# A change to a kernel

A Trainium2 kernel in Tile. Each change is traced through the code before it is run; then its result is given, and at the end why.

## The inputs

From the reference program:

~~~python
kernel_name = 'mk_xattn_ffn_d2_seqx_r4_0a30f8'
~~~

The reference program's inputs, by name, type and shape:

~~~text
x: float32 [16, 112, 256]
ctx_1024: float32 [16, 375, 256]
mask_BxS_bk1: bool [16, 112]
L0_xattn_Wq: float32 [256, 1024]
L0_xattn_Wk: float32 [256, 1024]
L0_xattn_Wv: float32 [256, 1024]
L0_xattn_Wo: float32 [1024, 256]
L0_xattn_bo: float32 [256]
L0_ffn_gate_w: float32 [2, 256]
L0_ffn_w1: float32 [2, 256, 1024]
L0_ffn_b1: float32 [2, 1024]
L0_ffn_w2: float32 [2, 1024, 256]
L0_ffn_b2: float32 [2, 256]
L0_ffn_sw1: float32 [256, 1024]
L0_ffn_sb1: float32 [1024]
L0_ffn_sw2: float32 [1024, 256]
L0_ffn_sb2: float32 [256]
L1_ffn_weight_int8: int8 [256, 256]
L1_ffn_weight_scale: float32 [256, 1]
L1_ffn_bias: float32 [256]
~~~

## The kernel

This version passes the check below.

~~~python
from contextlib import ExitStack
import concourse.bass as bass
import concourse.tile as tile
from concourse import bass_isa, mybir
from concourse._compat import with_exitstack
from concourse.masks import make_identity
F32 = mybir.dt.float32
I32 = mybir.dt.int32
BF16 = mybir.dt.bfloat16
I8 = mybir.dt.int8
U8 = mybir.dt.uint8
AF = mybir.ActivationFunctionType
ALU = mybir.AluOpType
AX = mybir.AxisListType
PSUM = bass.MemoryType.PSUM
P = 128
B, S, D = 16, 112, 256
SK = 375
KC, NKC = 125, 3
H, DH = 16, 64
INNER = H * DH
HID = 1024
DC = D // P
MC = INNER // P
FC = HID // P
GB = 2
NG = B // GB
GT = GB * S
EPS_LN = 1e-5
EPS_Q = 1e-5
NEG_BIG = 1e9
QSCALE = DH ** -0.5
ESCALE = D ** -0.5
ROUND = 1.5 * 2.0**23
UN = 4
UD = INNER // UN
WARM = 4
RSQRT_SEED = 0x5F3759DF
@with_exitstack
def tile_kernel(
    ctx: ExitStack,
    tc: tile.TileContext,
    x,
    ctx_in,
    mask_t,
    wq,
    wk,
    wv,
    wo,
    bo,
    gate_wt,
    w1,
    b1_t,
    w2,
    b2_t,
    sw1,
    sb1_t,
    sw2,
    sb2_t,
    wi8_t,
    wscale,
    bias,
    out,
):
    nc = tc.nc
    ctx.enter_context(tc.manual_schedule(engines={mybir.EngineType.PE}))
    wpool = ctx.enter_context(tc.tile_pool(name="weights", bufs=1))
    const = ctx.enter_context(tc.tile_pool(name="const", bufs=1))
    ctxp = ctx.enter_context(tc.tile_pool(name="ctx", bufs=6))
    tmp = ctx.enter_context(tc.tile_pool(name="tmp", bufs=2))
    small = ctx.enter_context(tc.tile_pool(name="small", bufs=4))
    first_att = ExitStack()
    awpool = first_att.enter_context(tc.tile_pool(name="att_weights", bufs=1))
    act = first_att.enter_context(tc.tile_pool(name="act", bufs=2))
    ps_sc = ctx.enter_context(tc.tile_pool(name="ps_sc", bufs=2, space=PSUM))
    ps_pp = ctx.enter_context(tc.tile_pool(name="ps_pp", bufs=1, space=PSUM))
    ps_pa = ctx.enter_context(tc.tile_pool(name="ps_pa", bufs=1, space=PSUM))
    ps_gen = ctx.enter_context(tc.tile_pool(name="ps_gen", bufs=2, space=PSUM))
    def gen(name):
        return ps_gen.tile([P, 512], F32, tag="gen", name=name)
    def turned(name):
        return ps_pp.tile([P, 512], F32, tag="pp", name=name)
    xall = const.tile([S, B, D], F32, tag="x", name="x")
    xs = [xall[:, b, :] for b in range(B)]
    ctx_nat = {}
    def load_ctx(b, again=False):
        t = ctxp.tile([KC, NKC, D], F32, tag="ctx_nat", name=f"ctx{b}_{int(again)}", bufs=3)
        nc.sync.dma_start(out=t, in_=ctx_in[b].rearrange("(c p) d -> p c d", p=KC))
        ctx_nat[b] = t
    def weight(src, name, dma, parts=1, pool=wpool):
        rows, cols = src.shape
        t = pool.tile([P, rows // P, cols], F32, tag=name, name=name)
        view = src.rearrange("(c p) n -> p c n", p=P)
        step = cols // parts
        for i in range(parts):
            sl = slice(i * step, (i + 1) * step)
            dma.dma_start(out=t[:, :, sl], in_=view[:, :, sl])
        return t
    t = ctxp.tile([KC, NKC, D], F32, tag="ctx_nat", name="ctx0_0", bufs=3)
    view = ctx_in[0].rearrange("(c p) d -> p c d", p=KC)
    nc.sync.dma_start(out=t[:S], in_=view[:S])
    nc.scalar.dma_start(out=xall[:, 0:2, :], in_=x[0:2].rearrange("b s d -> s b d"))
    nc.sync.dma_start(out=t[S:], in_=view[S:])
    ctx_nat[0] = t
    first_w = {
        n: awpool.tile([P, DC, INNER], F32, tag=n, name=n) for n in ("wk", "wq", "wv")
    }
    for k in range(UN):
        sl = slice(k * UD, (k + 1) * UD)
        for n, src, dma in (("wk", wk, nc.sync), ("wq", wq, nc.scalar), ("wv", wv, nc.sync)):
            dma.dma_start(
                out=first_w[n][:, :, sl], in_=src.rearrange("(c p) n -> p c n", p=P)[:, :, sl]
            )
        if k == 1:
            load_ctx(1)
    wk_sb, wq_sb, wv_sb = (first_w[n] for n in ("wk", "wq", "wv"))
    idle = tmp.tile([P, SK], F32, tag="e", name="idle", bufs=2)
    nc.vector.memset(idle, 0.0)
    pi = gen("pi")
    for _ in range(WARM):
        nc.tensor.matmul(pi[:, :SK], idle[:, :P], idle, start=True, stop=True)
    ident = const.tile([P, P], F32, tag="ident", name="ident")
    make_identity(nc, ident)
    ident16 = const.tile([P, P], BF16, tag="ident16", name="ident16")
    nc.vector.tensor_copy(ident16, ident)
    ones = const.tile([1, P], F32, tag="ones", name="ones")
    nc.vector.memset(ones, 1.0)
    def row_to_all(src, name):
        t = const.tile([S, D], F32, tag=name, name=name)
        nc.gpsimd.dma_start(out=t, in_=src.partition_broadcast(S))
        return t
    def small_const(src, name, dtype=F32):
        t = const.tile(list(src.shape), dtype, tag=name, name=name)
        nc.gpsimd.dma_start(out=t, in_=src)
        return t
    nc.sync.dma_start(out=xall[:, 2:4, :], in_=x[2:4].rearrange("b s d -> s b d"))
    bo_bc = row_to_all(bo, "bo")
    gw_sb = small_const(gate_wt, "gate")
    b1_sb = small_const(b1_t, "b1")
    sb1_sb = small_const(sb1_t, "sb1")
    b2_sb = small_const(b2_t, "b2")
    sb2_sb = small_const(sb2_t, "sb2")
    mask_sb = small_const(mask_t, "mask", I32)
    ws_bc = row_to_all(wscale, "wscale")
    bias_bc = row_to_all(bias, "bias")
    wi8_sb = tmp.tile([P, DC, D // 4], I32, tag="m1", name="wi8")
    nc.gpsimd.dma_start(out=wi8_sb, in_=wi8_t.rearrange("(c p) n -> p c n", p=P))
    wo_sb = weight(wo, "wo", nc.sync, 1, awpool)
    nc.sync.dma_start(out=xall[:, 4:, :], in_=x[4:].rearrange("b s d -> s b d"))
    sw1_sb = weight(sw1, "sw1", nc.sync)
    sw2_sb = weight(sw2, "sw2", nc.sync)
    w1_sb = [None, None]
    w2_sb = [None, None]
    for e in (1, 0):
        w1_sb[e] = weight(w1[e], f"w1_{e}", nc.sync)
        w2_sb[e] = weight(w2[e], f"w2_{e}", nc.sync)
    b2sum = const.tile([P, DC], F32, tag="b2sum", name="b2sum")
    nc.vector.tensor_tensor(b2sum, b2_sb[:, 0, :], b2_sb[:, 1, :], ALU.add)
    nc.vector.tensor_tensor(b2sum, b2sum, sb2_sb, ALU.add)
    negb = const.tile([S, B], F32, tag="negb", name="negb")
    nc.vector.tensor_scalar(negb, mask_sb.bitcast(U8), 1.0, NEG_BIG, ALU.subtract, ALU.mult)
    wi_sb = const.tile([P, DC, D], BF16, tag="wi", name="wi")
    nc.vector.tensor_copy(wi_sb, wi8_sb.bitcast(I8))
    def rsqrt(v, n, name):
        y = small.tile([S, n], F32, tag=f"rs_y{n}", name=f"y_{name}")
        t = small.tile([S, n], F32, tag=f"rs_t{n}", name=f"t_{name}")
        nc.vector.tensor_scalar(
            y.bitcast(I32), v.bitcast(I32), 1, None, ALU.logical_shift_right
        )
        nc.vector.tensor_scalar(
            y.bitcast(I32), y.bitcast(I32), -1.0, float(RSQRT_SEED), ALU.mult, ALU.add
        )
        for _ in range(3):
            nc.vector.tensor_tensor(t, y, y, ALU.mult)
            nc.vector.scalar_tensor_tensor(t, t, -0.5, v, ALU.mult, ALU.mult)
            nc.vector.scalar_tensor_tensor(y, t, 1.5, y, ALU.add, ALU.mult)
        return y
    def stats(bs, name):
        n = len(bs)
        mv = small.tile([S, n, 2], F32, tag=f"mv{n}", name=f"mv_{name}")
        for i, b in enumerate(bs):
            st = small.tile([S, 6], F32, tag="bn", name=f"bn_{name}_{i}")
            nc.vector.bn_stats(st, xs[b])
            nc.vector.bn_aggr(mv[:, i, :], st)
        v = small.tile([S, n], F32, tag=f"var{n}", name=f"var_{name}")
        nc.vector.tensor_scalar(v, mv[:, :, 1], EPS_LN, None, ALU.add)
        return mv, rsqrt(v, n, name)
    def normalize(b, mv, rstd, i, name):
        xn = tmp.tile([S, D], F32, tag="xn", name=f"xn_{name}_{b}", bufs=4)
        nc.vector.tensor_scalar(
            xn, xs[b], mv[:, i, 0:1], rstd[:, i : i + 1], ALU.subtract, ALU.mult
        )
        return xn
    def transposed(dst, src, name):
        pt = gen(f"pt_{name}")
        for c in range(DC):
            nc.tensor.transpose(
                pt[:, c * S : (c + 1) * S], src[:, c * P : (c + 1) * P], ident[:S, :S]
            )
        nc.scalar.copy(dst, pt[:, : DC * S].rearrange("p (c s) -> p c s", c=DC))
    ctxT, kT, vv, qT, xT0 = {}, {}, {}, {}, {}
    def ctxT_part(b, dc):
        if dc == 0:
            ctxT[b] = ctxp.tile([P, DC, SK], F32, tag="ctxT", name=f"ctxT{b}")
        pt = gen(f"pc_{b}_{dc}")
        for c in range(NKC):
            nc.tensor.transpose(
                pt[:, c * KC : (c + 1) * KC],
                ctx_nat[b][:, c, dc * P : (dc + 1) * P],
                ident[:KC, :KC],
            )
        nc.vector.tensor_copy(ctxT[b][:, dc, :], pt[:, :SK])
    def make_kT(b, m):
        pk = gen(f"pk_{b}_{m}")
        for dc in range(DC):
            nc.tensor.matmul(
                pk[:, :SK],
                wk_sb[:, dc, m * P : (m + 1) * P],
                ctxT[b][:, dc, :],
                start=(dc == 0),
                stop=(dc == DC - 1),
            )
        t = act.tile([P, SK], F32, tag="kT", name=f"kT_{b}_{m}", bufs=4)
        nc.scalar.copy(t, pk[:, :SK])
        kT[b, m] = t
    def make_v(b, k, cs):
        if cs[0] == 0:
            vv[b, k] = act.tile([KC, NKC, UD], F32, tag="v", name=f"v_{b}_{k}", bufs=2)
        pv = gen(f"pv_{b}_{k}_{cs[0]}")
        for n, c in enumerate(cs):
            for dc in range(DC):
                nc.tensor.matmul(
                    pv[:KC, n * UD : (n + 1) * UD],
                    ctxT[b][:, dc, c * KC : (c + 1) * KC],
                    wv_sb[:, dc, k * UD : (k + 1) * UD],
                    start=(dc == 0),
                    stop=(dc == DC - 1),
                )
        n = len(cs)
        nc.vector.tensor_copy(
            vv[b, k][:, cs[0] : cs[0] + n, :],
            pv[:KC, : n * UD].rearrange("p (c n) -> p c n", c=n),
        )
    norm0 = {}
    def q_norm(g):
        bs = range(g * GB, (g + 1) * GB)
        mv, rstd = stats(bs, f"l0_{g}")
        norm0[g] = [normalize(b, mv, rstd, i, "l0") for i, b in enumerate(bs)]
        for b in bs:
            nc.gpsimd.tensor_tensor(xs[b], xs[b], bo_bc, ALU.add)
    def q_turn(g, i):
        if i == 0:
            xT0[g] = act.tile([P, DC, GT], F32, tag="xT0", name=f"xT0_{g}", bufs=1)
        transposed(xT0[g][:, :, i * S : (i + 1) * S], norm0[g][i], f"x0_{g}_{i}")
    def make_q(g, m):
        pq = gen(f"pq_{g}_{m}")
        for dc in range(DC):
            nc.tensor.matmul(
                pq[:, :GT],
                wq_sb[:, dc, m * P : (m + 1) * P],
                xT0[g][:, dc, :],
                start=(dc == 0),
                stop=(dc == DC - 1),
            )
        t = act.tile([P, GT], F32, tag="qT", name=f"qT_{g}_{m}", bufs=MC + 2)
        if m % 2:
            nc.vector.tensor_scalar(t, pq[:, :GT], QSCALE, None, ALU.mult)
        else:
            nc.scalar.mul(t, pq[:, :GT], QSCALE)
        qT[g, m] = t
    probs, pTs, oT = {}, {}, {}
    def scores(u):
        b, k = divmod(u, UN)
        g, i = divmod(b, GB)
        tiles = []
        for j2 in range(2):
            m = 2 * k + j2
            sc = ps_sc.tile([P, 2, 512], F32, tag="sc", name=f"sc_{b}_{m}")
            for j in range(2):
                r = slice(j * DH, (j + 1) * DH)
                nc.tensor.matmul(
                    sc[:S, j, :SK],
                    qT[g, m][r, i * S : (i + 1) * S],
                    kT[b, m][r, :],
                    start=True,
                    stop=True,
                )
            tiles.append(sc)
        out_ps = []
        for j2, sc in enumerate(tiles):
            m = 2 * k + j2
            nmax = small.tile([S, 2], F32, tag="nmax", name=f"nmax_{b}_{m}")
            nc.vector.tensor_reduce(nmax, sc[:S, :, :SK], AX.X, ALU.max, negate=True)
            den = small.tile([S, 2], F32, tag="den", name=f"den_{b}_{m}")
            ps = []
            for j in range(2):
                p = act.tile([S, SK], F32, tag="p", name=f"p_{b}_{m}_{j}", bufs=6)
                nc.scalar.activation(
                    p, sc[:S, j, :SK], AF.Exp, bias=nmax[:, j : j + 1], accum_out=den[:, j : j + 1]
                )
                ps.append(p)
            rden = small.tile([S, 2], F32, tag="rden", name=f"rden_{b}_{m}")
            nc.vector.reciprocal(rden, den)
            for j in range(2):
                nc.gpsimd.tensor_scalar(ps[j], ps[j], rden[:, j : j + 1], None, ALU.mult)
            out_ps += ps
        probs[u] = out_ps
    def probs_T(p, name, on_act, pool, tag, bufs):
        pt = turned(f"pp_{name}")
        for c in range(NKC):
            nc.tensor.transpose(
                pt[:KC, c * S : (c + 1) * S], p[:, c * KC : (c + 1) * KC], ident[:S, :S]
            )
        t = pool.tile([KC, NKC * S], F32, tag=tag, name=f"pT_{name}", bufs=bufs)
        if on_act:
            nc.scalar.copy(t, pt[:KC, : NKC * S])
        else:
            nc.vector.tensor_copy(t, pt[:KC, : NKC * S])
        return t
    def unit_T(u, h):
        b, k = divmod(u, UN)
        pTs[u, h] = probs_T(probs[u][h], f"{b}_{k}_{h}", h % 2 == 0, act, "pT", 8)
    def weighted(u):
        b, k = divmod(u, UN)
        if k == 0:
            oT[b] = act.tile([P, MC, S], F32, tag="oT", name=f"oT_{b}")
        pa = ps_pa.tile([P, 512], F32, tag="pa", name=f"pa_{b}_{k}")
        for j2 in range(2):
            for c in range(NKC):
                for j in range(2):
                    h = 2 * j2 + j
                    nc.tensor.matmul(
                        pa[j * DH : (j + 1) * DH, j2 * S : (j2 + 1) * S],
                        vv[b, k][:, c, h * DH : (h + 1) * DH],
                        pTs[u, h][:, c * S : (c + 1) * S],
                        start=(c == 0),
                        stop=(c == NKC - 1),
                    )
        nc.vector.tensor_copy(
            oT[b][:, 2 * k : 2 * k + 2, :],
            pa[:, : 2 * S].rearrange("p (c s) -> p c s", c=2),
        )
    ffn_in, norm1 = {}, {}
    def attention_out(b):
        po = gen(f"po_{b}")
        for m in range(MC):
            nc.tensor.matmul(
                po[:S, :D], oT[b][:, m, :], wo_sb[:, m, :], start=(m == 0), stop=(m == MC - 1)
            )
        nc.vector.tensor_tensor(xs[b], po[:S, :D], xs[b], ALU.add)
        mv, rstd = stats([b], f"l1_{b}")
        norm1[b] = normalize(b, mv, rstd, 0, "l1")
    def ffn_turn(b):
        g, i = divmod(b, GB)
        if i == 0:
            ffn_in[g] = [
                tmp.tile([P, DC, GT], F32, tag=f"ffn_x{k}", name=f"ffn_x{k}_{g}") for k in range(2)
            ]
        xT, m1T = ffn_in[g]
        sl = slice(i * S, (i + 1) * S)
        xn = norm1[b]
        transposed(xT[:, :, sl], xn, f"x1_{b}")
    def gate(b):
        g, i = divmod(b, GB)
        xT, m1T = ffn_in[g]
        sl = slice(i * S, (i + 1) * S)
        xn = norm1[b]
        pg = gen(f"pg_{b}")
        for dc in range(DC):
            nc.tensor.matmul(
                pg[:S, :2], xT[:, dc, sl], gw_sb[:, dc, :], start=(dc == 0), stop=(dc == DC - 1)
            )
        gs = small.tile([S, 2], F32, tag="gs", name=f"gs_{b}")
        nc.vector.tensor_copy(gs, pg[:S, :2])
        second = small.tile([S, 1], F32, tag="second", name=f"second_{b}")
        nc.vector.tensor_tensor(second, gs[:, 1:2], gs[:, 0:1], ALU.is_gt)
        m1 = tmp.tile([S, D], F32, tag="m1", name=f"m1_{b}")
        nc.gpsimd.tensor_scalar(m1, xn, second, None, ALU.mult)
        norm1[b] = m1
    def ffn_turn_masked(b):
        g, i = divmod(b, GB)
        transposed(ffn_in[g][1][:, :, i * S : (i + 1) * S], norm1[b], f"m1_{b}")
    class Experts:
        def __init__(self, g):
            self.g, self.n, self.before = g, 0, None
            self.acc = None
            xT, m1T = ffn_in[g]
            self.steps = []
            for k, (src, wa, ba, wb) in enumerate(
                (
                    (xT, sw1_sb, sb1_sb, sw2_sb),
                    (m1T, w1_sb[1], b1_sb[:, 1, :], w2_sb[1]),
                    (xT, w1_sb[0], b1_sb[:, 0, :], w2_sb[0]),
                )
            ):
                self.steps += [(k, f, src, wa, ba, wb) for f in range(FC)]
        def second_layer(self, n, hT):
            _, f, _, _, _, wb = self.steps[n]
            for dc in range(DC):
                nc.tensor.matmul(
                    self.acc[:, dc, :GT],
                    wb[:, f, dc * P : (dc + 1) * P],
                    hT,
                    start=(n == 0),
                    stop=(n == len(self.steps) - 1),
                )
        def run(self, count):
            g = self.g
            if self.acc is None:
                self.acc = ps_sc.tile([P, 2, 512], F32, tag="sc", name=f"acc_{g}")
            for _ in range(count):
                n = self.n
                if n == len(self.steps):
                    return
                k, f, src, wa, ba, wb = self.steps[n]
                if k == 2 and f == 0:
                    xT, m1T = ffn_in[g]
                    nc.gpsimd.tensor_tensor(xT, xT, m1T, ALU.subtract)
                ph = gen(f"ph_{g}_{n}")
                for dc in range(DC):
                    nc.tensor.matmul(
                        ph[:, :GT],
                        wa[:, dc, f * P : (f + 1) * P],
                        src[:, dc, :],
                        start=(dc == 0),
                        stop=(dc == DC - 1),
                    )
                hT = tmp.tile([P, GT], F32, tag="hT", name=f"hT_{g}_{n}", bufs=3)
                if n % 2:
                    nc.vector.tensor_scalar(hT, ph[:, :GT], ba[:, f : f + 1], 0.0, ALU.add, ALU.max)
                else:
                    nc.scalar.activation(hT, ph[:, :GT], AF.Relu, bias=ba[:, f : f + 1])
                if self.before is not None:
                    self.second_layer(n - 1, self.before)
                self.before = hT
                self.n += 1
        def end(self):
            g = self.g
            self.second_layer(len(self.steps) - 1, self.before)
            yT = []
            for dc in range(DC):
                t = tmp.tile([P, GT], F32, tag="hT", name=f"yT_{g}_{dc}", bufs=3)
                nc.scalar.activation(t, self.acc[:, dc, :GT], AF.Identity, bias=b2sum[:, dc : dc + 1])
                yT.append(t)
            self.yT = yT
        def add(self):
            g, yT = self.g, self.yT
            for i in range(GB):
                b = g * GB + i
                py = gen(f"py_{b}")
                for dc in range(DC):
                    nc.tensor.transpose(
                        py[:S, dc * P : (dc + 1) * P], yT[dc][:, i * S : (i + 1) * S], ident
                    )
                nc.vector.tensor_tensor(xs[b], py[:S, :D], xs[b], ALU.add)
            mv, rstd = stats(range(g * GB, (g + 1) * GB), f"l2_{g}")
            for i in range(GB):
                norm2[g * GB + i] = normalize(g * GB + i, mv, rstd, i, "l2")
    norm2, xT2, es, rdens, aT = {}, {}, {}, {}, {}
    def second_1(b):
        xT2[b] = tmp.tile([P, DC, S], F32, tag="xT2", name=f"xT2_{b}")
        transposed(xT2[b], norm2[b], f"x2_{b}")
    def second_2(b):
        pe = gen(f"pe_{b}")
        for dc in range(DC):
            nc.tensor.matmul(
                pe[:S, :SK], xT2[b][:, dc, :], ctxT[b][:, dc, :], start=(dc == 0), stop=(dc == DC - 1)
            )
        e = tmp.tile([S, SK], F32, tag="e", name=f"e_{b}", bufs=2)
        nc.vector.tensor_scalar(e, pe[:S, :SK], ESCALE, negb[:, b : b + 1], ALU.mult, ALU.add)
        nmax = small.tile([S, 1], F32, tag="nmax2", name=f"nmax2_{b}")
        nc.vector.tensor_reduce(nmax, e, AX.X, ALU.max, negate=True)
        den = small.tile([S, 1], F32, tag="den2", name=f"den2_{b}")
        nc.scalar.activation(e, e, AF.Exp, bias=nmax, accum_out=den)
        rdens[b] = small.tile([S, 1], F32, tag="rden2", name=f"rden2_{b}")
        nc.vector.reciprocal(rdens[b], den)
        es[b] = e
    def second_3(b):
        aT[b] = probs_T(es[b], f"l2_{b}", b % 2 == 0, tmp, "aT", 2)
    def second_4(b):
        pa = gen(f"pa2_{b}")
        for c in range(NKC):
            nc.tensor.matmul(
                pa[:S, :D],
                aT[b][:, c * S : (c + 1) * S],
                ctx_nat[b][:, c, :],
                start=(c == 0),
                stop=(c == NKC - 1),
            )
        nc.vector.scalar_tensor_tensor(xs[b], pa[:S, :D], rdens[b], xs[b], ALU.mult, ALU.add)
    amax = const.tile([S, B], F32, tag="amax", name="amax")
    x3T = []
    def third(bs):
        mv, rstd = stats(bs, f"l3_{bs[0]}")
        for i, b in enumerate(bs):
            xn = normalize(b, mv, rstd, i, "l3")
            nc.vector.tensor_reduce(
                amax[:, b : b + 1], xn, AX.X, ALU.max, apply_absolute_value=True
            )
            nc.gpsimd.tensor_tensor(xs[b], xs[b], bias_bc, ALU.add)
            transposed(x3T[0][:, b, :, :], xn, f"x3_{b}")
    NU = B * UN
    extra = [[] for _ in range(NU + 8)]
    middle = [[] for _ in range(NU + 8)]
    def at(u, f, *a):
        extra[u].append((f, a))
    def mid(u, f, *a):
        middle[u].append((f, a))
    for b in range(B):
        u0 = b * UN
        if b + 1 < B:
            at(u0, ctxT_part, b + 1, 0)
            at(u0 + 1, ctxT_part, b + 1, 1)
        if b + 2 < B:
            at(u0 + 2, load_ctx, b + 2)
        at(u0 + UN + 1, attention_out, b)
        mid(u0 + UN + 2, ffn_turn, b)
        at(u0 + UN + 2, gate, b)
        mid(u0 + UN + 3, ffn_turn_masked, b)
    GU = GB * UN
    for g in range(NG - 1):
        at(g * GU, q_norm, g + 1)
        for i in range(GB):
            at(g * GU + 2 + i, q_turn, g + 1, i)
        for k in range(UN):
            for m in (2 * k, 2 * k + 1):
                at((g + 1) * GU - UN + k, make_q, g + 1, m)
    for k in range(1, UN):
        for m in (2 * k, 2 * k + 1):
            mid(k - 1, make_q, 0, m)
    experts = {}
    def block(g):
        experts[g] = Experts(g)
        experts[g].run(len(experts[g].steps))
        experts[g].end()
    def experts_add(g):
        experts[g].add()
    for g in range(NG - 2):
        u = (g + 1) * GU + UN - 1
        at(u, block, g)
        for i in range(GB):
            at(u, load_ctx, g * GB + i, True)
        mid(u + 1, experts_add, g)
        for i in range(GB):
            b = g * GB + i
            mid(u + 2 + i, second_1, b)
            at(u + 2 + i, second_2, b)
            mid(u + 3 + i, second_3, b)
            at(u + 3 + i, second_4, b)
    q_norm(0)
    for dc in range(DC):
        ctxT_part(0, dc)
    make_kT(0, 0)
    make_kT(0, 1)
    for i in range(GB):
        q_turn(0, i)
    for m in range(2):
        make_q(0, m)
    def unit(u, work=None):
        if u >= 2 and u - 2 < NU:
            weighted(u - 2)
        if u < NU:
            scores(u)
        nb, nk = divmod(u + 1, UN)
        vb, vk = divmod(u - 1, UN)
        has_k = u + 1 < NU
        has_p = 0 <= u - 1 < NU
        if has_p:
            unit_T(u - 1, 0)
        if has_k:
            make_kT(nb, 2 * nk)
        if has_p:
            unit_T(u - 1, 1)
            make_v(vb, vk, (0, 1))
        for f, a in middle[u]:
            f(*a)
        if work:
            work()
        if has_p:
            unit_T(u - 1, 2)
        if has_k:
            make_kT(nb, 2 * nk + 1)
        if has_p:
            unit_T(u - 1, 3)
            make_v(vb, vk, (2,))
        for f, a in extra[u]:
            f(*a)
    g6, g7 = NG - 2, NG - 1
    for i in range(GB):
        at(NU - 3, load_ctx, g6 * GB + i, True)
    for u in range(NU):
        unit(u)
    first = Experts(g6)
    for u in range(NU, NU + UN):
        unit(u, lambda: first.run(3))
        first.run(3)
    first.end()
    for i in range(GB):
        load_ctx(g7 * GB + i, True)
    first_att.close()
    fin = ctx.enter_context(tc.tile_pool(name="final", bufs=1))
    x3T.append(fin.tile([P, B, DC, S], F32, tag="x3T", name="x3T"))
    last = Experts(g7)
    b0 = g6 * GB
    early = list(range(0, B - 2 * GB))
    work = [
        lambda: third(early[0:4]),
        lambda: (third(early[4:8]), second_1(b0)),
        lambda: (second_2(b0), second_1(b0 + 1)),
        lambda: (second_2(b0 + 1), third(early[8:12])),
        lambda: (second_3(b0), second_3(b0 + 1)),
        lambda: (second_4(b0), second_4(b0 + 1)),
        lambda: third([b0, b0 + 1]),
    ]
    for n in range(8):
        last.run(3)
        if n == 0:
            first.add()
        if n < len(work):
            work[n]()
    last.end()
    last.add()
    b1 = g7 * GB
    for f in (second_1, second_2, second_3, second_4):
        for i in range(GB):
            f(b1 + i)
    third([b1, b1 + 1])
    amax1 = const.tile([S, 1], F32, tag="amax1", name="amax1")
    nc.vector.tensor_reduce(amax1, amax, AX.X, ALU.max)
    pm = gen("pm")
    nc.tensor.transpose(pm[:1, :S], amax1, ident[:S, :S])
    top = const.tile([1, 1], F32, tag="top", name="top")
    nc.vector.tensor_reduce(top, pm[:1, :S], AX.X, ALU.max)
    pb = gen("pb")
    nc.tensor.matmul(pb[:, :1], ones, top, start=True, stop=True)
    xscale = const.tile([P, 1], F32, tag="xscale", name="xscale")
    nc.vector.tensor_scalar(xscale, pb[:, :1], 1.0 / 127.0, EPS_Q, ALU.mult, ALU.max)
    rscale = const.tile([P, 1], F32, tag="rscale", name="rscale")
    nc.vector.reciprocal(rscale, xscale)
    wsx = fin.tile([S, 2, D], F32, tag="wsx", name="wsx")
    for j in range(2):
        nc.gpsimd.tensor_scalar(wsx[:, j, :], ws_bc, xscale[:S, :], None, ALU.mult)
    for pair in range(B // 2):
        t = x3T[0][:, 2 * pair : 2 * pair + 2, :, :]
        nc.vector.tensor_scalar(t, t, rscale, 127.0, ALU.mult, ALU.min)
        nc.vector.tensor_scalar(t, t, -128.0, ROUND, ALU.max, ALU.add)
        xi = fin.tile([P, 2, DC, S], BF16, tag="xi", name=f"xi_{pair}", bufs=3)
        nc.scalar.add(xi, t, -ROUND)
        pf = gen(f"pf_{pair}")
        for j in range(2):
            for c in range(DC):
                nc.tensor.matmul(
                    pf[:S, j * D : (j + 1) * D],
                    xi[:, j, c, :],
                    wi_sb[:, c, :],
                    start=(c == 0),
                    stop=(c == DC - 1),
                )
        y = fin.tile([S, 2, D], F32, tag="y", name=f"y_{pair}", bufs=3)
        nc.vector.tensor_tensor(
            y, pf[:S, : 2 * D].rearrange("p (j d) -> p j d", j=2), wsx, ALU.mult
        )
        nc.gpsimd.tensor_tensor(y, y, xall[:, 2 * pair : 2 * pair + 2, :], ALU.add)
        nc.sync.dma_start(
            out=out[2 * pair : 2 * pair + 2].rearrange("b s d -> s b d"), in_=y
        )
def kernel(**inputs):
    import numpy as np
    import concourse.bacc as bacc
    from concourse.bass_utils import run_bass_kernel_spmd
    def columns(a, lead):
        a = a.reshape(*lead, -1, P)
        return np.moveaxis(a, -1, 0)
    a = {k: np.asarray(v) for k, v in inputs.items()}
    laid = {
        "x": a["x"],
        "ctx": a["ctx_1024"],
        "mask_t": a["mask_BxS_bk1"].T,
        "wq": a["L0_xattn_Wq"],
        "wk": a["L0_xattn_Wk"],
        "wv": a["L0_xattn_Wv"],
        "wo": a["L0_xattn_Wo"],
        "bo": a["L0_xattn_bo"],
        "gate_wt": columns(a["L0_ffn_gate_w"], (2,)).transpose(0, 2, 1),
        "w1": a["L0_ffn_w1"],
        "b1_t": columns(a["L0_ffn_b1"], (2,)),
        "w2": a["L0_ffn_w2"],
        "b2_t": columns(a["L0_ffn_b2"], (2,)),
        "sw1": a["L0_ffn_sw1"],
        "sb1_t": columns(a["L0_ffn_sb1"], ()),
        "sw2": a["L0_ffn_sw2"],
        "sb2_t": columns(a["L0_ffn_sb2"], ()),
        "wi8_t": a["L1_ffn_weight_int8"].T,
        "wscale": a["L1_ffn_weight_scale"].reshape(-1),
        "bias": a["L1_ffn_bias"],
    }
    nc = bacc.Bacc("TRN2", target_bir_lowering=False, num_devices=1)
    arrays, args = {}, []
    for name, v in laid.items():
        v = np.ascontiguousarray(v)
        if v.dtype.itemsize == 1:
            v = v.view(np.int32)
        arrays[f"in_{name}"] = v
        args.append(
            nc.dram_tensor(f"in_{name}", v.shape, mybir.dt.from_np(v.dtype), kind="ExternalInput").ap()
        )
    out = nc.dram_tensor("out_0", (B, S, D), F32, kind="ExternalOutput").ap()
    with tile.TileContext(nc) as tc:
        tile_kernel(tc, *args, out)
    r = run_bass_kernel_spmd(nc, [arrays], core_ids=[0])
    return r.results[0]["out_0"]
~~~

## The check

Each version is built for the chip and then run in the instruction-level simulator with its race detector on. The run must end, and the outputs must be finite and agree with the reference within bounds. A version can fail by a data race, a semaphore race, a deadlock, NaN or inf, wrong values, a read of memory that it has not written, or a refusal by the build. The simulator fills memory that was never written with NaN and refuses most reads of bytes that still belong to an earlier tile. Tile gives a tile its slot at its first write; tiles of one tag take their slots in the order in which the code first writes them, while other ready work may be reordered; a deadlock over slots is found when the kernel is built. The race detector takes semaphore waits and drains, with what follows from them, as order. Queue order serves between TensorE's matmuls and transposes, except in the row-tile case below; on another engine it does not order a compute instruction's write after an earlier compute instruction's read, whatever the distance. It also counts as data races, when nothing orders them, two engines on one PSUM bank and 32-partition quadrant, reads included; two matmuls from different row tiles of one tiling mode into one bank and quadrant; and two Pool instructions in which different Q7 cores both read or both write the same 16 partitions, the cores being counted from each operand's start partition. A wait on an engine's compute instruction covers its earlier compute instructions. Most reads of SBUF or PSUM bytes last written under another tensor's name are refused, padding included.

## Change 1, to the kernel above

~~~diff
--- before.py
+++ after.py
@@ -63,7 +63,7 @@
     out,
 ):
     nc = tc.nc
-    ctx.enter_context(tc.manual_schedule(engines={mybir.EngineType.PE}))
+    ctx.enter_context(tc.manual_schedule())
     wpool = ctx.enter_context(tc.tile_pool(name="weights", bufs=1))
     const = ctx.enter_context(tc.tile_pool(name="const", bufs=1))
     ctxp = ctx.enter_context(tc.tile_pool(name="ctx", bufs=6))
@@ -98,10 +98,13 @@
         return t
     t = ctxp.tile([KC, NKC, D], F32, tag="ctx_nat", name="ctx0_0", bufs=3)
     view = ctx_in[0].rearrange("(c p) d -> p c d", p=KC)
-    nc.sync.dma_start(out=t[:S], in_=view[:S])
-    nc.scalar.dma_start(out=xall[:, 0:2, :], in_=x[0:2].rearrange("b s d -> s b d"))
+    nc.scalar.dma_start(out=t[:S], in_=view[:S])
+    nc.sync.dma_start(out=xall[:, 0:2, :], in_=x[0:2].rearrange("b s d -> s b d"))
     nc.sync.dma_start(out=t[S:], in_=view[S:])
     ctx_nat[0] = t
+    ones = const.tile([1, P], F32, tag="ones", name="ones")
+    nc.vector.memset(ones, 1.0)
+    nc.scalar.activation(ones[:, 0:1], ones[:, 1:2], AF.Identity)
     first_w = {
         n: awpool.tile([P, DC, INNER], F32, tag=n, name=n) for n in ("wk", "wq", "wv")
     }
@@ -114,6 +117,16 @@
         if k == 1:
             load_ctx(1)
     wk_sb, wq_sb, wv_sb = (first_w[n] for n in ("wk", "wq", "wv"))
+    nc.sync.dma_start(out=xall[:, 2:4, :], in_=x[2:4].rearrange("b s d -> s b d"))
+    wo_sb = weight(wo, "wo", nc.sync, 1, awpool)
+    nc.sync.dma_start(out=xall[:, 4:, :], in_=x[4:].rearrange("b s d -> s b d"))
+    sw1_sb = weight(sw1, "sw1", nc.sync)
+    sw2_sb = weight(sw2, "sw2", nc.sync)
+    w1_sb = [None, None]
+    w2_sb = [None, None]
+    for e in (1, 0):
+        w1_sb[e] = weight(w1[e], f"w1_{e}", nc.sync)
+        w2_sb[e] = weight(w2[e], f"w2_{e}", nc.sync)
     idle = tmp.tile([P, SK], F32, tag="e", name="idle", bufs=2)
     nc.vector.memset(idle, 0.0)
     pi = gen("pi")
@@ -121,10 +134,6 @@
         nc.tensor.matmul(pi[:, :SK], idle[:, :P], idle, start=True, stop=True)
     ident = const.tile([P, P], F32, tag="ident", name="ident")
     make_identity(nc, ident)
-    ident16 = const.tile([P, P], BF16, tag="ident16", name="ident16")
-    nc.vector.tensor_copy(ident16, ident)
-    ones = const.tile([1, P], F32, tag="ones", name="ones")
-    nc.vector.memset(ones, 1.0)
     def row_to_all(src, name):
         t = const.tile([S, D], F32, tag=name, name=name)
         nc.gpsimd.dma_start(out=t, in_=src.partition_broadcast(S))
@@ -133,7 +142,6 @@
         t = const.tile(list(src.shape), dtype, tag=name, name=name)
         nc.gpsimd.dma_start(out=t, in_=src)
         return t
-    nc.sync.dma_start(out=xall[:, 2:4, :], in_=x[2:4].rearrange("b s d -> s b d"))
     bo_bc = row_to_all(bo, "bo")
     gw_sb = small_const(gate_wt, "gate")
     b1_sb = small_const(b1_t, "b1")
@@ -145,22 +153,14 @@
     bias_bc = row_to_all(bias, "bias")
     wi8_sb = tmp.tile([P, DC, D // 4], I32, tag="m1", name="wi8")
     nc.gpsimd.dma_start(out=wi8_sb, in_=wi8_t.rearrange("(c p) n -> p c n", p=P))
-    wo_sb = weight(wo, "wo", nc.sync, 1, awpool)
-    nc.sync.dma_start(out=xall[:, 4:, :], in_=x[4:].rearrange("b s d -> s b d"))
-    sw1_sb = weight(sw1, "sw1", nc.sync)
-    sw2_sb = weight(sw2, "sw2", nc.sync)
-    w1_sb = [None, None]
-    w2_sb = [None, None]
-    for e in (1, 0):
-        w1_sb[e] = weight(w1[e], f"w1_{e}", nc.sync)
-        w2_sb[e] = weight(w2[e], f"w2_{e}", nc.sync)
     b2sum = const.tile([P, DC], F32, tag="b2sum", name="b2sum")
-    nc.vector.tensor_tensor(b2sum, b2_sb[:, 0, :], b2_sb[:, 1, :], ALU.add)
-    nc.vector.tensor_tensor(b2sum, b2sum, sb2_sb, ALU.add)
     negb = const.tile([S, B], F32, tag="negb", name="negb")
-    nc.vector.tensor_scalar(negb, mask_sb.bitcast(U8), 1.0, NEG_BIG, ALU.subtract, ALU.mult)
     wi_sb = const.tile([P, DC, D], BF16, tag="wi", name="wi")
-    nc.vector.tensor_copy(wi_sb, wi8_sb.bitcast(I8))
+    def late_constants():
+        nc.vector.tensor_tensor(b2sum, b2_sb[:, 0, :], b2_sb[:, 1, :], ALU.add)
+        nc.vector.tensor_tensor(b2sum, b2sum, sb2_sb, ALU.add)
+        nc.vector.tensor_scalar(negb, mask_sb.bitcast(U8), 1.0, NEG_BIG, ALU.subtract, ALU.mult)
+        nc.vector.tensor_copy(wi_sb, wi8_sb.bitcast(I8))
     def rsqrt(v, n, name):
         y = small.tile([S, n], F32, tag=f"rs_y{n}", name=f"y_{name}")
         t = small.tile([S, n], F32, tag=f"rs_t{n}", name=f"t_{name}")
@@ -170,9 +170,14 @@
         nc.vector.tensor_scalar(
             y.bitcast(I32), y.bitcast(I32), -1.0, float(RSQRT_SEED), ALU.mult, ALU.add
         )
+        w = small.tile([S, n], F32, tag=f"rs_w{n}", name=f"w_{name}")
+        nc.vector.tensor_scalar(w, v, -0.5, None, ALU.mult)
         for _ in range(3):
-            nc.vector.tensor_tensor(t, y, y, ALU.mult)
-            nc.vector.scalar_tensor_tensor(t, t, -0.5, v, ALU.mult, ALU.mult)
+            if n == 1:
+                nc.vector.scalar_tensor_tensor(t, y, w, y, ALU.mult, ALU.mult)
+            else:
+                nc.vector.tensor_tensor(t, y, y, ALU.mult)
+                nc.vector.tensor_tensor(t, t, w, ALU.mult)
             nc.vector.scalar_tensor_tensor(y, t, 1.5, y, ALU.add, ALU.mult)
         return y
     def stats(bs, name):
@@ -209,7 +214,10 @@
                 ctx_nat[b][:, c, dc * P : (dc + 1) * P],
                 ident[:KC, :KC],
             )
-        nc.vector.tensor_copy(ctxT[b][:, dc, :], pt[:, :SK])
+        if b == 0:
+            nc.scalar.copy(ctxT[b][:, dc, :], pt[:, :SK])
+        else:
+            nc.vector.tensor_copy(ctxT[b][:, dc, :], pt[:, :SK])
     def make_kT(b, m):
         pk = gen(f"pk_{b}_{m}")
         for dc in range(DC):
@@ -269,10 +277,10 @@
             nc.scalar.mul(t, pq[:, :GT], QSCALE)
         qT[g, m] = t
     probs, pTs, oT = {}, {}, {}
+    soft = {}
     def scores(u):
         b, k = divmod(u, UN)
         g, i = divmod(b, GB)
-        tiles = []
         for j2 in range(2):
             m = 2 * k + j2
             sc = ps_sc.tile([P, 2, 512], F32, tag="sc", name=f"sc_{b}_{m}")
@@ -285,26 +293,27 @@
                     start=True,
                     stop=True,
                 )
-            tiles.append(sc)
-        out_ps = []
-        for j2, sc in enumerate(tiles):
-            m = 2 * k + j2
             nmax = small.tile([S, 2], F32, tag="nmax", name=f"nmax_{b}_{m}")
             nc.vector.tensor_reduce(nmax, sc[:S, :, :SK], AX.X, ALU.max, negate=True)
-            den = small.tile([S, 2], F32, tag="den", name=f"den_{b}_{m}")
-            ps = []
-            for j in range(2):
-                p = act.tile([S, SK], F32, tag="p", name=f"p_{b}_{m}_{j}", bufs=6)
-                nc.scalar.activation(
-                    p, sc[:S, j, :SK], AF.Exp, bias=nmax[:, j : j + 1], accum_out=den[:, j : j + 1]
-                )
-                ps.append(p)
-            rden = small.tile([S, 2], F32, tag="rden", name=f"rden_{b}_{m}")
-            nc.vector.reciprocal(rden, den)
-            for j in range(2):
-                nc.gpsimd.tensor_scalar(ps[j], ps[j], rden[:, j : j + 1], None, ALU.mult)
-            out_ps += ps
-        probs[u] = out_ps
+            soft[u, j2] = (sc, nmax)
+        probs[u] = []
+    def exps(u, j2):
+        sc, nmax = soft.pop((u, j2))
+        den = small.tile([S, 2], F32, tag="den", name=f"den_{u}_{j2}")
+        for j in range(2):
+            p = act.tile([S, SK], F32, tag="p", name=f"p_{u}_{j2}_{j}", bufs=8)
+            nc.scalar.activation(
+                p, sc[:S, j, :SK], AF.Exp, bias=nmax[:, j : j + 1], accum_out=den[:, j : j + 1]
+            )
+            probs[u].append(p)
+        soft[u, j2] = den
+    def divide(u, j2):
+        den = soft.pop((u, j2))
+        rden = small.tile([S, 2], F32, tag="rden", name=f"rden_{u}_{j2}")
+        nc.vector.reciprocal(rden, den)
+        for j in range(2):
+            p = probs[u][2 * j2 + j]
+            nc.gpsimd.tensor_scalar(p, p, rden[:, j : j + 1], None, ALU.mult)
     def probs_T(p, name, on_act, pool, tag, bufs):
         pt = turned(f"pp_{name}")
         for c in range(NKC):
@@ -319,7 +328,7 @@
         return t
     def unit_T(u, h):
         b, k = divmod(u, UN)
-        pTs[u, h] = probs_T(probs[u][h], f"{b}_{k}_{h}", h % 2 == 0, act, "pT", 8)
+        pTs[u, h] = probs_T(probs[u][h], f"{b}_{k}_{h}", h >= 2, act, "pT", 8)
     def weighted(u):
         b, k = divmod(u, UN)
         if k == 0:
@@ -439,7 +448,7 @@
             self.second_layer(len(self.steps) - 1, self.before)
             yT = []
             for dc in range(DC):
-                t = tmp.tile([P, GT], F32, tag="hT", name=f"yT_{g}_{dc}", bufs=3)
+                t = tmp.tile([P, GT], F32, tag="yT", name=f"yT_{g}_{dc}")
                 nc.scalar.activation(t, self.acc[:, dc, :GT], AF.Identity, bias=b2sum[:, dc : dc + 1])
                 yT.append(t)
             self.yT = yT
@@ -472,8 +481,7 @@
         nc.vector.tensor_reduce(nmax, e, AX.X, ALU.max, negate=True)
         den = small.tile([S, 1], F32, tag="den2", name=f"den2_{b}")
         nc.scalar.activation(e, e, AF.Exp, bias=nmax, accum_out=den)
-        rdens[b] = small.tile([S, 1], F32, tag="rden2", name=f"rden2_{b}")
-        nc.vector.reciprocal(rdens[b], den)
+        rdens[b] = den
         es[b] = e
     def second_3(b):
         aT[b] = probs_T(es[b], f"l2_{b}", b % 2 == 0, tmp, "aT", 2)
@@ -487,18 +495,20 @@
                 start=(c == 0),
                 stop=(c == NKC - 1),
             )
-        nc.vector.scalar_tensor_tensor(xs[b], pa[:S, :D], rdens[b], xs[b], ALU.mult, ALU.add)
+        rden = small.tile([S, 1], F32, tag="rden2", name=f"rden2_{b}")
+        nc.vector.reciprocal(rden, rdens[b])
+        nc.vector.scalar_tensor_tensor(xs[b], pa[:S, :D], rden, xs[b], ALU.mult, ALU.add)
     amax = const.tile([S, B], F32, tag="amax", name="amax")
     x3T = []
     def third(bs):
         mv, rstd = stats(bs, f"l3_{bs[0]}")
-        for i, b in enumerate(bs):
-            xn = normalize(b, mv, rstd, i, "l3")
+        rows = [normalize(b, mv, rstd, i, "l3") for i, b in enumerate(bs)]
+        for b, xn in zip(bs, rows):
+            transposed(x3T[0][:, b, :, :], xn, f"x3_{b}")
             nc.vector.tensor_reduce(
                 amax[:, b : b + 1], xn, AX.X, ALU.max, apply_absolute_value=True
             )
             nc.gpsimd.tensor_tensor(xs[b], xs[b], bias_bc, ALU.add)
-            transposed(x3T[0][:, b, :, :], xn, f"x3_{b}")
     NU = B * UN
     extra = [[] for _ in range(NU + 8)]
     middle = [[] for _ in range(NU + 8)]
@@ -519,15 +529,16 @@
         mid(u0 + UN + 3, ffn_turn_masked, b)
     GU = GB * UN
     for g in range(NG - 1):
-        at(g * GU, q_norm, g + 1)
+        at(g * GU + 2, q_norm, g + 1)
         for i in range(GB):
-            at(g * GU + 2 + i, q_turn, g + 1, i)
+            mid(g * GU + 4, q_turn, g + 1, i)
         for k in range(UN):
             for m in (2 * k, 2 * k + 1):
                 at((g + 1) * GU - UN + k, make_q, g + 1, m)
     for k in range(1, UN):
         for m in (2 * k, 2 * k + 1):
             mid(k - 1, make_q, 0, m)
+    at(1, late_constants)
     experts = {}
     def block(g):
         experts[g] = Experts(g)
@@ -556,35 +567,50 @@
         q_turn(0, i)
     for m in range(2):
         make_q(0, m)
+    blocks = {(g + 1) * GU + UN - 1 for g in range(NG - 2)}
     def unit(u, work=None):
-        if u >= 2 and u - 2 < NU:
-            weighted(u - 2)
-        if u < NU:
-            scores(u)
         nb, nk = divmod(u + 1, UN)
         vb, vk = divmod(u - 1, UN)
+        has_s = u < NU
         has_k = u + 1 < NU
         has_p = 0 <= u - 1 < NU
+        has_w = u >= 2 and u - 2 < NU
+        after_block = u - 1 in blocks
+        if has_w and after_block:
+            weighted(u - 2)
+        if has_s:
+            scores(u)
+            exps(u, 0)
+        if has_w and not after_block:
+            weighted(u - 2)
+        if has_k:
+            make_kT(nb, 2 * nk)
+        if has_s:
+            exps(u, 1)
         if has_p:
             unit_T(u - 1, 0)
-        if has_k:
-            make_kT(nb, 2 * nk)
+        if has_s:
+            divide(u, 0)
         if has_p:
+            make_v(vb, vk, (0, 1))
             unit_T(u - 1, 1)
-            make_v(vb, vk, (0, 1))
+        if has_s:
+            divide(u, 1)
         for f, a in middle[u]:
             f(*a)
         if work:
             work()
-        if has_p:
-            unit_T(u - 1, 2)
         if has_k:
             make_kT(nb, 2 * nk + 1)
         if has_p:
+            unit_T(u - 1, 2)
+            make_v(vb, vk, (2,))
+        if has_p and u in blocks:
             unit_T(u - 1, 3)
-            make_v(vb, vk, (2,))
         for f, a in extra[u]:
             f(*a)
+        if has_p and u not in blocks:
+            unit_T(u - 1, 3)
     g6, g7 = NG - 2, NG - 1
     for i in range(GB):
         at(NU - 3, load_ctx, g6 * GB + i, True)
@@ -640,7 +666,8 @@
     wsx = fin.tile([S, 2, D], F32, tag="wsx", name="wsx")
     for j in range(2):
         nc.gpsimd.tensor_scalar(wsx[:, j, :], ws_bc, xscale[:S, :], None, ALU.mult)
-    for pair in range(B // 2):
+    pfs = {}
+    def quantized(pair):
         t = x3T[0][:, 2 * pair : 2 * pair + 2, :, :]
         nc.vector.tensor_scalar(t, t, rscale, 127.0, ALU.mult, ALU.min)
         nc.vector.tensor_scalar(t, t, -128.0, ROUND, ALU.max, ALU.add)
@@ -656,14 +683,21 @@
                     start=(c == 0),
                     stop=(c == DC - 1),
                 )
+        pfs[pair] = pf
+    def stored(pair):
         y = fin.tile([S, 2, D], F32, tag="y", name=f"y_{pair}", bufs=3)
         nc.vector.tensor_tensor(
-            y, pf[:S, : 2 * D].rearrange("p (j d) -> p j d", j=2), wsx, ALU.mult
+            y, pfs[pair][:S, : 2 * D].rearrange("p (j d) -> p j d", j=2), wsx, ALU.mult
         )
         nc.gpsimd.tensor_tensor(y, y, xall[:, 2 * pair : 2 * pair + 2, :], ALU.add)
         nc.sync.dma_start(
             out=out[2 * pair : 2 * pair + 2].rearrange("b s d -> s b d"), in_=y
         )
+    for pair in range(B // 2 + 1):
+        if pair < B // 2:
+            quantized(pair)
+        if pair > 0:
+            stored(pair - 1)
 def kernel(**inputs):
     import numpy as np
     import concourse.bacc as bacc
~~~

### Trace

Step 1, the diff in order.
- `manual_schedule()` loses its PE-only restriction.
- The first loads swap queues; `ones` moves up and gains a ScalarE self-copy.
- Weight and x loads move up on sync; `ident16` goes.
- Four constant computations move into `late_constants`, at extra[1].
- `rsqrt` gains `rs_w`; batch 0's ctxT copy moves to ScalarE.
- `scores` splits into scores/exps/divide; `p` goes from 6 to 8 slots.
- `yT` gets its own tag with 2 slots.
- The den2 reciprocal moves to `second_4`.
- `third` normalizes all rows before any transpose.
- `q_norm` and `q_turn` shift; `unit` is reordered.
- The final loop is staggered into `quantized` and `stored`.

Step 2, `manual_schedule()`. The old call named only PE as an engine kept in written order. The new call names none. Its default is not printed; since `engines=` narrowed the set, the natural reading is that every engine now issues as written. Then each tag must have a slot freed by instructions that stand earlier in the code than the next first write.

Step 3, `ones`. The memset writes [1,128], then ScalarE writes column 0 from column 1 through Identity, giving 1.0. Different engines, so Tile puts a wait there. Later the `pb` matmul reads 1.0 everywhere. Closed by `nc.vector.memset(ones, 1.0)`.

Step 4, late constants. `wi8` sits in tag "m1" (2 slots) and is read at extra[1]. The first `m1` writes are gate(0) at extra[6] and gate(1) at extra[10], after that read. b2sum is first used in block(0) at u=11, negb at u=13. All are written at u=1, under the same names.

Step 5, `rsqrt`. w = -0.5v. For n=1, t = (y·w)·y with w a [S,1] scalar; for n>1, t = y·y·w. Both equal the old -0.5·v·y². All operands are in SBUF on partitions 0–111. Values agree.

Step 6, SBUF total, in bytes per partition with 32-byte padding.
- weights 49152; att_weights 32768.
- const: x 16384, ident and ones 1024, three broadcasts 3072, wi 1024, small ones 512 = 22016.
- ctx: 9216 + 6·3008 = 27264.
- tmp: e 3008, m1 2048, xn 4096, ffn_x 7168, hT 2688, yT 1792, xT2 1792, aT 2688 = 25280.
- small: 24 tags of 128 = 3072.
- act: kT 6016, v 6144, xT0 1792, qT 8960, p 12032, pT 10752, oT 7168 = 52864.

The sum is 212416. The Trainium skill's SBUF page leaves about 208 KiB usable. It fits with about 400 bytes spare, unless `make_identity`, which is not printed, allocates more.

Step 7, the split softmax. In unit u, four `p` tiles are written by exps(u,0) and exps(u,1) before unit_T(u-1,0). Unit u-1 holds its four until the end of unit u; unit u-2's were read by the end of unit u-1. That is 4+4 = 8, against bufs=8. At u=0 only 4 are live; at u=64 none is written. The two `sc` tiles are both read by exps within the unit, and `acc` comes only in extra, afterwards. At u in `blocks`, unit_T(u-1,3) precedes the block, and weighted(u-1) in unit u+1 follows it. `v`: make_v(u-1) follows weighted(u-2), so at most two are live.

Step 8, PSUM tags. `gen` has 2 slots: q0, q1, s0, q2, s1. quantized(2) needs pf_0's slot, and stored(0) stands earlier. Closed by `if pair > 0: stored(pair - 1)`. `yT`: add(g) precedes the next end(), and first.add() precedes last.end().

Step 9, den2. The sum stays in `den2` (4 slots) from second_2 to second_4. At most two batches are open. The reciprocal reads it before the product, on VectorE, with the same arithmetic.

Step 10, tag `xn` in the steady loop: 4 slots. q_norm at u≡2 (mod 8) takes two, after gate in the same extra list has read norm1. q_turn at mid u≡4 is registered before experts_add, so two are read before two more are written. At u≡5, second_1 frees one and attention_out adds one. At most 3 are live; no block here.

Step 11, tag `xn` in the tail. Trip n=0 runs `last.run(3)`, then `first.add()`, then `work[0]()`. first.add() normalizes batches 12 and 13: norm2[12] and norm2[13] take two slots. Their readers are second_1(12) in work[1] and second_1(13) in work[2], both later. work[0] is `third(early[0:4])`, whose new line is `rows = [normalize(b, mv, rstd, i, "l3") for i, b in enumerate(bs)]`. It writes four xn tiles before any is read. Slots wanted: 2+4 = 6, against `bufs=4`.

Step 12, can one come free? Rows 0 and 1 take the last two slots. Row 2's normalize on VectorE needs a release.
- Row 0's tile is released after its PE transposes and its `nc.vector.tensor_reduce`. That reduce stands in the second loop, behind the normalizes of rows 2 and 3 on VectorE. In written order it cannot issue first.
- norm2[12] is released after second_1(12)'s transposes on PE. In written PE order, these stand behind row 2's transposes, which wait for row 2's normalize.

Both routes come back to row 2's normalize. The old `third` transposed and reduced each row before the next normalize, needing only 2+1 slots plus overlap.

Step 13, the other calls. third(early[4:8]) in work[1] runs before second_1(12), again 6 for 4. third(early[8:12]) comes after both second_1 calls and fits. If VectorE were still reorderable, row 0's reduce could go ahead and free a slot, so the finding leans on step 2.

Step 14, forecast. No race or wrong value was found. The cycle at `third(early[0:4])` holds on every timing once VectorE keeps written order, and slot cycles are found at build. The SBUF margin of about 400 bytes ranks below it. The forecast is a deadlock over the `xn` slots.

Verdict before the run: it deadlocks (chance of passing: 9 in 100).

### Result

The version deadlocked.

~~~text
DeadlockException: Deadlock detected!
Tile ctx15_1_9147 (needed by I-9148, InstDMACopy from kernel.py::88) is waiting for a slot of tag 'ctx_nat' of pool 'ctx' (bufs=3); all of that tag's slots are held by ctx12_1_8667, ctx13_1_8669, ctx14_1_9145.
Tile xn_l3_2_9245 (needed by I-9246, InstTensorScalarPtr from kernel.py::195) is waiting for a slot of tag 'xn' of pool 'tmp' (bufs=4); all of that tag's slots are held by xn_l2_12_9207, xn_l2_13_9209, xn_l3_0_9241, xn_l3_1_9243.
If the tiles on a line above must be live at the same time, raise bufs= for their tag or give some of them another tag.
  line 742, in kernel: with tile.TileContext(nc) as tc:
~~~

## Trying a fix

Steps 11 and 12 found this fault. The line for xn_l3_2_9245 shows it: xn_l2_12, xn_l2_13, xn_l3_0 and xn_l3_1 fill the four slots. Row tiles for `third` need slots apart from norm2's. The ctx_nat line only waits for `second_4(12)`, further on in PE order.

~~~diff
--- before.py
+++ after.py
@@ -191,6 +191,6 @@
         nc.vector.tensor_scalar(v, mv[:, :, 1], EPS_LN, None, ALU.add)
         return mv, rsqrt(v, n, name)
-    def normalize(b, mv, rstd, i, name):
-        xn = tmp.tile([S, D], F32, tag="xn", name=f"xn_{name}_{b}", bufs=4)
+    def normalize(b, mv, rstd, i, name, pool=tmp):
+        xn = pool.tile([S, D], F32, tag="xn", name=f"xn_{name}_{b}", bufs=4)
         nc.vector.tensor_scalar(
             xn, xs[b], mv[:, i, 0:1], rstd[:, i : i + 1], ALU.subtract, ALU.mult
@@ -503,5 +503,5 @@
     def third(bs):
         mv, rstd = stats(bs, f"l3_{bs[0]}")
-        rows = [normalize(b, mv, rstd, i, "l3") for i, b in enumerate(bs)]
+        rows = [normalize(b, mv, rstd, i, "l3", fin) for i, b in enumerate(bs)]
         for b, xn in zip(bs, rows):
             transposed(x3T[0][:, b, :, :], xn, f"x3_{b}")
~~~

Four rows now fit the four slots of `fin`, and each later call reuses slots whose transposes and reduces stand earlier. norm2 keeps its own slots in `tmp`. `fin` grows by 4096 bytes to 29312, within the 85632 that closing `first_att` frees, while raising `xn` in `tmp` would exceed the about 400 bytes spare. ctx15 can follow once `second_4(12)` runs. The remaining risk is a fault that the build never reached, such as a race. Chance of passing: 87 in 100.

The patched version passed the check.

The run confirms that separate slots for the `third` rows remove the deadlock; the patched version was not run on a chip. It does not test the space that raising `bufs` in `tmp` would need. The patch cures the fault and adds no ordering within `third`: all rows are still normalized first. It gives up 4096 bytes in `fin`. The same argument closes `third(early[4:8])`, so no other place needs mending.

## Why change 1 failed

The rule is in the message and in the check's text: a tile waits while all its tag's slots are held, and tiles of one tag are first written in code order. If each slot's release itself waits for that first write, directly or behind an instruction that waits for it on an engine kept in written order, the wait never ends. That VectorE keeps written order rests on `manual_schedule()` without `engines=`, which fits the result though its default is not printed.

Before the change, `third` transposed and reduced each row inside its loop, and VectorE was left out of the manual schedule.

On a chip. The build stops while the instructions are being ordered, so no program exists and nothing reaches a chip.

The trace in hindsight. Steps 11 and 12 decided it, with the reading of VectorE's order in step 2.

Step 7 is false in "`acc` comes only in extra, afterwards". The accumulator of g6 is first taken through `work()` in `unit(64)`, from `lambda: first.run(3)`, and that of g7 by `last.run(3)` in the tail. No harm follows, since `scores` has stopped at NU = 64.

Step 2 rested on an unprinted default, and the result fits its reading. Its last sentence is too strong: `ctx15_1` takes a slot that `second_4` frees later in the code, and the patched version keeps that order and passed. A later release on another engine serves if it does not wait for the tile, directly or behind an instruction that waits for it on an engine kept in written order. Step 6 left `make_identity` open; the patched version keeps the tiles and `bufs` that step counts and was built, so the space sufficed. The further shortage that step 13 found at `third(early[4:8])` is gone from the patched version, whose norm2 tiles and `third` rows share no slots. The `ctx_nat` line was not foreseen.

To carry over. When a loop is split so that all its tiles of one tag are written before any is read, add the tiles of that tag still waiting for a later reader, and compare the sum with `bufs`. Do this above all when the same change narrows the scheduler's freedom to reorder that engine.
